# A change to a kernel

A Trainium2 kernel in raw Bass. Each change is traced through the code before it is run; then its result is given, and at the end why.

## The inputs

From the reference program:

~~~python
kernel_name = 'mk_decoder_preln_d1_seqx_r4_0e5453'
~~~

The reference program's inputs, by name, type and shape:

~~~text
x: float32 [8, 512, 256]
ctx_1024: float32 [8, 512, 256]
L0_attn_W_A: float32 [16, 256]
L0_attn_W_V: float32 [256, 256]
L0_attn_W_O: float32 [256, 256]
L0_attn_b_O: float32 [256]
L0_xattn_WK: float32 [256, 256]
L0_xattn_WV: float32 [256, 256]
L0_xattn_WQ: float32 [256, 256]
L0_ffn_router_w: float32 [256, 16]
L0_ffn_wg_r: float32 [16, 256, 64]
L0_ffn_wu_r: float32 [16, 256, 64]
L0_ffn_wd_r: float32 [16, 64, 256]
L0_ffn_wg_s: float32 [2, 256, 128]
L0_ffn_wu_s: float32 [2, 256, 128]
L0_ffn_wd_s: float32 [2, 128, 256]
~~~

## The kernel

This version passes the check below. Parts that the changes do not touch are left out, as marked.

~~~python
from contextlib import ExitStack
import concourse.bass as bass
from concourse import mybir
P = 128
ALU = mybir.AluOpType
ACT = mybir.ActivationFunctionType
AX = mybir.AxisListType
F32 = mybir.dt.float32
F16 = mybir.dt.float16
BF16 = mybir.dt.bfloat16
U32 = mybir.dt.uint32
I32 = mybir.dt.int32
B, S, E = 8, 512, 256
H, D = 16, 16
NE, MR = 16, 64
C = S // P
K2 = E // P
NSH = 2
PAIRS = NE * MR // P
MID = NSH + PAIRS
# ... lines 21 to 24 left out
SLOTS = 3
X_H = 256.0
X_W = 64.0
# ... lines 28 to 34 left out
X_MID = 16.0
TURNED = ["mix.0", "mix.1", "combT", "h2.0", "h2.1", "pt0", "pt1", "p0", "pt2", "p1", "pt3", "p2", "p3", "h3.0", "h3.1",
          "h1.0", "h1.1", "none"]
SCORE = ["z", "g0", "g1", "g2", "s0", "s1", "g3", "s2", "g4", "s3", "g5", "g6", "g7", "g8", "g9", "none"]
ROWS = ["logit", "v0", "v2", "u0", "o0", "o2", "u1", "u2", "u3", "u4", "u5", "u6", "u7", "u8", "u9", "none"]
AHEAD = 3
# ... lines 41 to 46 stand in the diff
        self.sem, self.per_round, self.before = sem, per_round, before
    def at(self, n, count):
        return n * self.per_round + (count + self.before)
class Banks:
    def __init__(self, order, banks, ready, taken):
        assert len(order) % 2 == 0
        self.order, self.banks = order, banks
        self.reached = {}
        n = len(order)
        self.ready, self.taken = Signal(ready, n, n), Signal(taken, n, n)
    def bank(self, use):
        return self.banks[self.order.index(use) % 2]
# ... lines 59 to 62 left out
    def is_taken(self, it, use):
        return self.taken.at(it, self.order.index(use) + 1)
    def is_free(self, it, use):
        return self.taken.at(it, self.order.index(use) - 1)
    def reach(self, eng, signal, it, use=None):
        key = (id(eng), signal is self.ready)
        at = self.reached.get(key, 0)
        to = len(self.order) if use is None else self.order.index(use)
        if to > at:
            eng.wait_ge(signal.sem, signal.at(it, at))
            eng.sem_inc(signal.sem, to - at)
        self.reached[key] = 0 if use is None else to + 1
# ... lines 75 to 77 left out
    def take(self, dve, it, use):
        self.reach(dve, self.taken, it, use)
# ... lines 80 to 86 left out
def decoder_layer(nc, x, xr, ctxT, wa, wv, wo, bo, wq, wk, wvx, rw, gu_s, wd_s, gu_r, wd_r, out):
    with ExitStack() as ctx:
        def sb(name, shape, dt=F32):
            return ctx.enter_context(nc.sbuf_tensor(name, shape, dt))
        def bank(name, shape=(P, 512), dt=F32):
            return ctx.enter_context(nc.psum_tensor(name, list(shape), dt))
        def sem(name):
            return ctx.enter_context(nc.semaphore(name))
        def sig(name, per_batch, before=0):
            return Signal(sem(name), per_batch, before)
# ... lines 97 to 105 left out
        w_d = sb("w_d", [P, 2, MID, E], F16)
# ... lines 107 to 126 left out
        toep = sb("toep", [P, 2, H, S], F16)
# ... lines 128 to 146 left out
        x_out = sb("x_out", [P, C, E])
# ... lines 148 to 152 left out
        l_shift = sb("l_shift", [P, C, NE])
        l_exp = sb("l_exp", [P, C, NE])
        e2_in = sb("e2_in", [P, C])
        e2 = sb("e2", [P, C])
# ... lines 157 to 164 left out
        combT = sb("combT", [NE, S])
        gated = sb("gated", [P, SLOTS, S])
        mid = sb("mid", [P, 2, SLOTS, S], F16)
# ... lines 168 to 192 left out
        staged, at = {}, 0
# ... lines 194 to 199 left out
                at += k * n
            staged[name] = flat.rearrange("p (k n) -> p k n", k=k)
        comb_rows = stage[:, 0:PAIRS * S].rearrange("p (q s) -> p q s", q=PAIRS)
# ... lines 203 to 208 stand in the diff
                  probT[:].rearrange("p a n (k e) -> p a (n k) e", e=E))]
        for n in range(3):
            q_v = [stage[:, 1024 * (2 * n + i):1024 * (2 * n + i + 1)].bitcast(F16) for i in range(2)]
# ... lines 212 to 214 left out
        turned = Banks(TURNED, [bank(f"turned{k}") for k in range(2)], sem("turned_ready"), sem("turned_taken"))
        score = Banks(SCORE, [bank(f"score{k}") for k in range(2)], sem("score_ready"), sem("score_taken"))
        rows = Banks(ROWS, [bank(f"rows{k}") for k in range(2)], sem("rows_ready"), sem("rows_taken"))
        wide = bank("wide", [P, 2, 512])
        comb_dram = nc.dram_tensor("comb_scratch", [NE, S], F32, kind="Internal").ap()
# ... lines 220 to 231 left out
        held = {eng.engine: sem(f"held_{n}") for n, eng in (("dve", nc.vector), ("pool", nc.gpsimd), ("sp", nc.sync))}
        x_loaded = sig("x_loaded", 16)
        xb_loaded = sig("xb_loaded", 16)
        c_loaded = [sem(f"c_loaded{n}") for n in range(B)]
        ctx_stored = [sem(f"ctx_stored{n}") for n in range(B)]
# ... lines 237 to 239 left out
        y_stored = sig("y_stored", 16, 16)
# ... lines 241 to 274 left out
        x_kept = sig("x_kept", 1, 1)
# ... lines 276 to 278 left out
        shifted = sig("shifted", 2)
        l_exped = sig("l_exped", 2)
        weighed = sig("weighed", 8)
        comb_stored = sig("comb_stored", 16)
        comb_loaded = [sig(f"comb_loaded{n}", 32) for n in range(2)]
        tanh_done = sig("tanh_done", MID)
        opened = sig("opened", PAIRS)
# ... lines 286 to 292 stand in the diff
            eng.sem_inc(held[eng.engine], 1)
        def backwards(row):
# ... lines 295 to 301 stand in the diff
                iteration(1, True, True, False, True)
            for it, c in CONTEXT_IN.items():
                iteration(it, True, True, True, True, c)
            with eng.Fori(2 + len(CONTEXT_IN), B - 1) as it:
# ... lines 306 to 312 stand in the diff
            return (pairs[n][1][:, half, 2 * (u - K2):2 * (u - K2) + 2].rearrange("p c e -> p (c e)"), X_VX / X_W)
        block = ctx.enter_context(nc.Block())
        @block.sync
        def _(sp):
            def load_x(b, turned_in=None):
                if turned_in is not None:
                    sp.wait_ge(turned.ready.sem, turned.is_ready(turned_in, "h1.1"))
                elif not isinstance(b, int) or b > 0:
                    sp.wait_ge(h1p_split.sem, h1p_split.at(b - 4, 1))
                sp.dma_start(x_in[:], xr[b].rearrange("(c p) e -> p c e", p=P)).then_inc(x_loaded.sem, 16)
            def load_residual(b):
                if not isinstance(b, int) or b > 0:
                    sp.wait_ge(rows.taken.sem, rows.is_taken(b, "o2"))
                sp.dma_start(x_bo[:], x[b].rearrange("(c p) e -> p c e", p=P)).then_inc(xb_loaded.sem, 16)
# ... lines 327 to 331 left out
            def move_h1(b):
                sp.wait_ge(rows.ready.sem, rows.is_ready(b - 1, "v2"))
# ... lines 334 to 336 left out
            def load_context(n):
                if n >= 2:
                    sp.wait_ge(c_split.sem, c_split.at(n - 2 if n < B - 1 else n - 1, K2))
                sp.dma_start(cT_ins[n], ctxT[n].rearrange("(k p) s -> p k s", p=P)).then_inc(c_loaded[n], 16)
            def store_context(n):
                sp.wait_ge(ctx_taken.sem, ctx_taken.at(n, UNITS))
                for dram, buf, inner in ((q_dram, pairs[n][0], "p a k s -> p (a k s)"),
                                         (v_dram, pairs[n][1], "p a c e -> p (a c e)")):
                    sp.dma_start(dram[n], buf.rearrange(inner)).then_inc(ctx_stored[n], 16)
            def fetch_context(it, b):
                if isinstance(b, int):
                    sp.wait_ge(ctx_stored[b], 32)
# ... lines 349 to 354 stand in the diff
                if name == "wk":
                    load_context(0)
                    sp.dma_start(b_o[:], bo.partition_broadcast(P)).then_inc(bo_loaded, 16)
                if name == "wo":
                    sp.wait_ge(const_made, 1)
                    sp.dma_start(z_dram.rearrange("b r s -> (b r) s")[:, 0:PAD].rearrange("(n p) s -> p n s", p=P),
# ... lines 361 to 363 left out
            def iteration(it, f, m, d, n, c=None):
                if m and d:
                    move_mix(it - 1)
                if f:
                    sp.wait_ge(z_split.sem, z_split.at(it, 1))
# ... lines 369 to 383 stand in the diff
                    load_residual(it)
                if f and m and not d:
                    load_context(4)
                    load_context(5)
                if f:
                    sp.wait_ge(z_stored.sem, z_stored.at(it, 16))
                    if not m:
                        sp.wait_ge(pads_stored, 16)
                    if m:
                        sp.wait_ge(mix_ready.sem, mix_ready.at(it - 1, 2))
                    for a in range(2):
                        src = z_dram[it, a * H:(a + 1) * H, PAD - P + 1:ZROW]
                        skewed = bass.AP(src.tensor, src.offset, [[1, P], [ZROW, H], [1, S]])
                        sp.dma_start(toep[:, a], skewed).then_inc(toep_loaded.sem, 16)
# ... lines 398 to 411 left out
                if c is not None:
                    store_context(c)
                    if c + 1 < B:
# ... lines 415 to 419 left out
                if d:
                    sp.wait_ge(y_taken.sem, y_taken.at(it - 2, 2))
                    sp.dma_start(out[it - 2].rearrange("(c p) e -> p c e", p=P), x_out[:]).then_inc(y_stored.sem, 16)
# ... lines 423 to 430 stand in the diff
            pool.memset(ident[:], 0.0).then_inc(const_made, 1)
            pool.memset(future[:], 0.0).then_inc(const_made, 1)
# ... lines 433 to 442 left out
            pool.sem_inc(x_kept.sem, 1)
            pool.sem_inc(mid_split.sem, MID)
            def reciprocal_deviation(b, n):
                hold(pool, aggr_done[n], aggr_done[n].at(b, 1))
                pool.tensor_scalar(var_eps[n][:], mean_var[n][:, :, 1], EPS, X_H ** -2, ALU.add,
# ... lines 448 to 457 stand in the diff
                for c in range(C):
                    last = pool.tensor_tensor(x_bo[:, c], x_bo[:, c], b_o[:], ALU.add)
# ... lines 460 to 465 left out
            def iteration(it, f, m, d, n, c=None):
                first = f and m and not d
                if f and not m:
                    part_context_columns(0)
                if m:
                    add_bias(it - 1)
                if c is not None:
                    part_context_columns(c)
                if d:
                    part_mid(it - 2, 0)
                if first:
                    part_context_columns(2)
                    part_context_columns(3)
                if m:
                    reciprocal_deviation(it - 1, 1)
                for j in range(MID):
                    if d and j:
                        part_mid(it - 2, j)
                    if f and not m and j == 2:
                        part_context_columns(1)
                    if first and j in (0, 2):
                        part_context_columns(4 + j // 2)
                    if n and j == (4 if d else 5 if m else 1):
                        reciprocal_deviation(it + 1, 0)
# ... lines 490 to 496 stand in the diff
            def part_weights(some):
                for i in some:
# ... lines 499 to 501 left out
                    act.activation(dst[:, 0, k, at], staged[name][:, k, at], ACT.Copy, scale=X_W).then_inc(w_hi, 1)
            def part_product():
                for k in range(K2):
                    act.wait_ge(qk_product, k + 1)
                    act.activation(w_qk[:, 0, k], wide[:, k, 0:E], ACT.Copy,
                                   scale=X_QK / (X_W * X_W * 16)).then_inc(qk_hi, 1)
            def part_turned(it, b, dst, hi, use):
                for k in range(K2):
                    act.wait_ge(turned.ready.sem, turned.is_ready(it, f"{use}.{k}"))
                    act.activation(dst[:, 0, k], turned.bank(f"{use}.{k}")[:], ACT.Copy).then_inc(hi.sem, 1)
            def part_h1(b):
# ... lines 513 to 515 left out
                act.activation(h1p[:, 0].rearrange("p k c e -> p c k e"), x_in[:].rearrange("p c (k e) -> p c k e", k=K2),
                               ACT.Copy).then_inc(h1p_hi.sem, 1)
# ... lines 518 to 525 left out
            def part_values(it, b, c):
                act.wait_ge(rows.ready.sem, rows.is_ready(it, f"v{c}"))
                act.activation(val[:, 0, c:c + 2].rearrange("p c e -> p (c e)"), rows.bank(f"v{c}")[:], ACT.Copy,
                               scale=X_V / (X_H * X_W)).then_inc(val_hi.sem, 1)
            def part_context_columns(n):
# ... lines 531 to 533 left out
                for k in range(K2):
                    act.activation(cTs[n % 2][:, 0, k], cT_ins[n][:, k], ACT.Copy).then_inc(c_hi.sem, 1)
            def part_context(n, units):
                if n in SAME_PAIR and 0 in units:
                    act.wait_ge(ctx_stored[SAME_PAIR[n]], 32)
                for u in units:
                    act.wait_ge(ctx_ready.sem, ctx_ready.at(n, u + 1))
                    dst, scale = context_unit(n, u, 0)
                    act.activation(dst, wide[:, u % 2], ACT.Copy, scale=scale).then_inc(ctx_hi.sem, 1)
            def exp_scores(it, b, c):
                act.wait_ge(score_maxed.sem, score_maxed.at(b, c + 1))
                n = P * (c + 1)
                act.activation(prob[:, c % 2, 0:n], score.bank(f"s{c}")[:, 0:n], ACT.Exp, bias=s_bias[:, c:c + 1],
                               scale=1 / (X_Q * X_H), accum_out=s_sum[:, c:c + 1]).then_inc(prob_ready.sem, 1)
            def part_prob(it, b, c):
                act.wait_ge(turned.ready.sem, turned.is_ready(it, f"pt{c}"))
# ... lines 550 to 563 stand in the diff
                act.wait_ge(score.taken.sem, score.is_taken(b, "z"))
                act.activation(z_parts[:, 0], z_exp[:], ACT.Copy, scale=z_rsum[:]).then_inc(z_hi.sem, 1)
            def keep_x(b):
                act.wait_ge(h_ready[2].sem, h_ready[2].at(b, 2))
                act.wait_ge(y_stored.sem, y_stored.at(b, 0))
                act.activation(x_out[:], x_res[:], ACT.Copy).then_inc(x_kept.sem, 1)
            def z_powers(b):
                act.wait_ge(z_maxed.sem, z_maxed.at(b, 2))
                act.activation(z_exp[:], backwards(score.bank("z")[0:H, :]), ACT.Exp, bias=z_bias[:],
                               scale=D ** -0.5 / (X_H * X_W), accum_out=z_sum[:]).then_inc(z_exped.sem, 1)
            def iteration(it, f, m, d, n, c=None):
# ... lines 575 to 577 left out
                    part_weights(range(10, 12))
                    part_context(1, (2, 3))
                    part_weights(range(12, len(pieces)))
# ... lines 581 to 589 stand in the diff
                for g in range(K2):
                    if first:
                        take_first_mix(g)
                    elif m:
# ... lines 594 to 651 left out
                if d:
                    part_mid(it - 2, MID - 1)
                if n and d:
                    z_powers(it + 1)
                elif n:
                    part_turned(it, it + 1, h1T, h1T_hi, "h1")
            part_weights(range(EARLY))
            part_turned(-1, 0, h1T, h1T_hi, "h1")
            part_product()
# ... lines 661 to 667 stand in the diff
            for banks in (score, rows):
                dve.sem_inc(banks.taken.sem, len(banks.order))
            for n in range(3):
                dve.sem_inc(h_ready[n].sem, 1)
            dve.sem_inc(y_taken.sem, 4)
            def part_weights(some):
                for i in some:
# ... lines 675 to 677 left out
                    dve.scalar_tensor_tensor(dst[:, 1, k, at], staged[name][:, k, at], X_W, dst[:, 0, k, at],
                                             ALU.mult, ALU.subtract).then_inc(w_lo, 1)
            def part_product():
                for k in range(K2):
                    dve.wait_ge(qk_hi, k + 1)
                    dve.scalar_tensor_tensor(w_qk[:, 1, k], wide[:, k, 0:E], X_QK / (X_W * X_W * 16), w_qk[:, 0, k],
                                             ALU.mult, ALU.subtract).then_inc(qk_lo, 1)
# ... lines 685 to 694 left out
            def normalise(b, it, n, src, dst):
                if n:
                    dve.wait_ge(turned.ready.sem, turned.was_ready(it, f"h{n + 1}.1"))
# ... lines 698 to 726 left out
            def part_values(it, b, c):
                rows.take(dve, it, f"v{c}")
                dve.wait_ge(val_hi.sem, val_hi.at(b, c // 2 + 1))
                dve.scalar_tensor_tensor(val[:, 1, c:c + 2].rearrange("p c e -> p (c e)"), rows.bank(f"v{c}")[:],
                                         X_V / (X_H * X_W), val[:, 0, c:c + 2].rearrange("p c e -> p (c e)"),
                                         ALU.mult, ALU.subtract).then_inc(rows.taken.sem, 1)
# ... lines 733 to 739 left out
            def score_max(it, b, c):
                score.take(dve, it, f"s{c}")
                dve.wait_ge(score.ready.sem, score.is_ready(it, f"s{c}"))
# ... lines 743 to 745 left out
                dve.tensor_scalar(s_bias[:, c:c + 1], s_nmax[:, c:c + 1], 1 / (X_Q * X_H), None,
                                  ALU.mult).then_inc(score_maxed.sem, 1)
            def score_sum(it, b, c):
                dve.wait_ge(prob_ready.sem, prob_ready.at(b, c + 1))
                dve.tensor_scalar(s_scaled[:, c:c + 1], s_sum[:, c:c + 1], X_P * X_VX, None,
                                  ALU.mult).then_inc(prob_scaled.sem, 1)
                dve.wait_ge(prob_scaled.sem, prob_scaled.at(b, c + 1))
                dve.reciprocal(s_rsum[:, c:c + 1], s_scaled[:, c:c + 1]).then_inc(score.taken.sem, 1)
            def part_prob(it, b, c):
                turned.take(dve, it, f"pt{c}")
                dve.wait_ge(probT_hi.sem, probT_hi.at(b, c + 1))
                n = P * (c + 1)
                dve.scalar_tensor_tensor(probT[:, 1, c % 2, 0:n], turned.bank(f"pt{c}")[:, 0:n], X_P,
                                         probT[:, 0, c % 2, 0:n], ALU.mult, ALU.subtract).then_inc(turned.taken.sem, 1)
            def attended(it, c):
                turned.take(dve, it, f"p{c}")
                dve.wait_ge(score.taken.sem, score.is_taken(it, f"s{c}"))
# ... lines 763 to 792 stand in the diff
                dve.tensor_scalar(logit[:], rows.bank("logit")[:, 0:C * NE].rearrange("p (c e) -> p c e", c=C),
                                  1 / (X_H * X_W), None, ALU.mult).then_inc(rows.taken.sem, 1)
                hold(dve, rows.taken, rows.is_taken(it, "logit"))
                for c in range(C):
                    last = dve.max(top[:, c], logit[:, c])
                last.then_inc(topped.sem, 1)
                hold(dve, topped, topped.at(b, 1))
                for c in range(C):
                    last = dve.max_index(top_i[:, c], top[:, c], logit[:, c])
                last.then_inc(top_found.sem, 1)
                dve.tensor_tensor(e2_in[:], top[:, :, 1], top[:, :, 0], ALU.subtract).then_inc(shifted.sem, 1)
                dve.tensor_tensor(l_shift[:], logit[:], top[:, :, 0:1].to_broadcast([P, C, NE]),
                                  ALU.subtract).then_inc(shifted.sem, 1)
                dve.wait_ge(top_found.sem, top_found.at(b, 1))
                dve.tensor_copy(top_f[:], top_i[:, :, 0:2]).then_inc(weighed.sem, 1)
            def z_invert(b):
                dve.wait_ge(z_exped.sem, z_exped.at(b, 1))
                dve.tensor_scalar(z_scaled[:], z_sum[:], 1 / X_Z, None, ALU.mult).then_inc(z_summed.sem, 1)
                dve.wait_ge(z_summed.sem, z_summed.at(b, 1))
                dve.reciprocal(z_rsum[:], z_scaled[:]).then_inc(score.taken.sem, 1)
# ... lines 813 to 816 left out
            def weigh(b):
                dve.wait_ge(l_exped.sem, l_exped.at(b, 2))
                dve.reduce_sum(l_sum[:], l_exp[:], AX.X).then_inc(weighed.sem, 1)
                dve.tensor_scalar(w_one[:], e2[:], 1.0, None, ALU.add).then_inc(weighed.sem, 1)
                dve.wait_ge(weighed.sem, weighed.at(b, 3))
                dve.scalar_tensor_tensor(w_den[:], l_sum[:], 1e-9, w_one[:], ALU.mult, ALU.add).then_inc(weighed.sem, 1)
                dve.wait_ge(weighed.sem, weighed.at(b, 4))
                dve.reciprocal(w_1[:], w_den[:]).then_inc(weighed.sem, 1)
                dve.wait_ge(weighed.sem, weighed.at(b, 5))
                dve.tensor_tensor(w_2[:], w_1[:], e2[:], ALU.mult).then_inc(weighed.sem, 1)
            def combine(b):
                dve.wait_ge(weighed.sem, weighed.at(b, 6))
                for c in range(C):
                    dve.tensor_scalar(comb1[:, c], expert_no[:], top_f[:, c, 0:1], w_1[:, c:c + 1],
                                      ALU.is_equal, ALU.mult)
                    last = dve.tensor_scalar(comb2[:, c], expert_no[:], top_f[:, c, 1:2], w_2[:, c:c + 1],
                                             ALU.is_equal, ALU.mult)
                last.then_inc(weighed.sem, 1)
                dve.wait_ge(weighed.sem, weighed.at(b, 7))
                dve.tensor_tensor(comb[:], comb1[:], comb2[:], ALU.add).then_inc(weighed.sem, 1)
            def take_comb(it):
                turned.take(dve, it, "combT")
                dve.wait_ge(turned.ready.sem, turned.is_ready(it, "combT"))
                dve.tensor_copy(combT[:], turned.bank("combT")[0:NE, :]).then_inc(turned.taken.sem, 1)
# ... lines 841 to 846 left out
            def iteration(it, f, m, d, n, c=None):
# ... lines 848 to 855 left out
                if d:
                    turned.take(dve, it, "combT")
                    route(it, it - 2)
                if f and (not d or c == 6):
                    z_max(it)
                if f and not first and (not d or c == 6):
# ... lines 862 to 873 stand in the diff
                    part_mix(it - 1, 0)
                if d:
                    combine(it - 2)
# ... lines 877 to 897 left out
                if m:
                    dve.wait_ge(x_biased.sem, x_biased.at(it - 1, 1))
                    dve.wait_ge(x_kept.sem, x_kept.at(it - 2, 1))
                    for k in range(0, C, 2):
                        rows.take(dve, it, f"o{k}")
                        dve.wait_ge(rows.ready.sem, rows.is_ready(it, f"o{k}"))
                        dve.scalar_tensor_tensor(x_res[:, k:k + 2],
                                                 rows.bank(f"o{k}")[:].rearrange("p (c e) -> p c e", c=2),
                                                 1 / (X_MIX * X_W), x_bo[:, k:k + 2], ALU.mult,
                                                 ALU.add).then_inc(rows.taken.sem, 1)
# ... lines 908 to 964 left out
                if not d:
                    for banks in (score, rows):
                        banks.reach(dve, banks.taken, it)
                else:
                    rows.reach(dve, rows.taken, it)
                if m:
                    part_turned(it, it - 1, h3T, h3T_hi, "h3")
                if n and d:
                    score.reach(dve, score.taken, it)
                    z_max(it + 1)
                elif n:
                    part_turned(it, it + 1, h1T, h1T_hi, "h1")
# ... lines 977 to 988 stand in the diff
            part_weights(range(2, EARLY))
            part_turned(-1, 0, h1T, h1T_hi, "h1")
            turned.reach(dve, turned.taken, -1)
# ... lines 992 to 998 stand in the diff
            for banks in (score, rows):
                pe.sem_inc(banks.ready.sem, len(banks.order))
            pe.wait_ge(const_made, 9)
            def turn(it, use, src):
                for k in range(K2):
                    turned.fill(pe, it, f"{use}.{k}")
                    for c in range(C):
                        last = pe.transpose(turned.bank(f"{use}.{k}")[:, P * c:P * c + P], src[:, c, P * k:P * k + P],
                                            ident[:])
                    last.then_inc(turned.ready.sem, 1)
            def turn_halves(it, use, src, made, b):
# ... lines 1010 to 1012 left out
                for c in range(C):
                    if c % 2 == 0:
                        pe.wait_ge(made.sem, made.at(b, c // 2 + 1))
                    for k in range(K2):
                        last = pe.transpose(turned.bank(f"{use}.{k}")[:, P * c:P * c + P], src[:, c, P * k:P * k + P],
                                            ident[:])
                        if c == C - 1:
                            last.then_inc(turned.ready.sem, 1)
            def project(it, use, src, w):
# ... lines 1022 to 1027 left out
                last.then_inc(rows.ready.sem, 1)
# ... lines 1029 to 1071 left out
            def z_product(b):
# ... lines 1073 to 1076 left out
                last.then_inc(score.ready.sem, 1)
            def toeplitz(it, b, g):
                if g == 0:
                    pe.wait_ge(toep_loaded.sem, toep_loaded.at(b, 32))
                    pe.wait_ge(rows.taken.sem, rows.is_taken(it - 1, "v2"))
                pe.wait_ge(y_taken.sem, y_taken.at(b, g - 3))
# ... lines 1083 to 1090 left out
            def scores(it, c):
                n = P * (c + 1)
                to = score.bank(f"s{c}")
# ... lines 1094 to 1097 left out
                pe.matmul(to[:, n - P:n], ident16[:], future[:], start=False, stop=True,
                          skip_group_check=True).then_inc(score.ready.sem, 1)
            def turn_probs(it, b, c):
                turned.fill(pe, it, f"pt{c}")
                pe.wait_ge(prob_ready.sem, prob_ready.at(b, c + 1))
                for t in range(c + 1):
                    last = pe.transpose(turned.bank(f"pt{c}")[:, P * t:P * t + P], prob[:, c % 2, P * t:P * t + P],
                                        ident[:])
                last.then_inc(turned.ready.sem, 1)
            def attend(it, c):
                turned.fill(pe, it, f"p{c}")
                pe.wait_ge(turned.taken.sem, turned.is_taken(it, f"pt{c}"))
                for t in range(c + 1):
# ... lines 1111 to 1119 stand in the diff
                                            parts(w_gu, k, slice(2 * P * j + at, 2 * P * j + at + P)),
                                            parts(h3T, k, slice(None)), start=(k == 0), stop=(k == K2 - 1))
                    last.then_inc(banks.ready.sem, 1)
            def turn_comb(it):
                turned.fill(pe, it, "combT")
                pe.wait_ge(weighed.sem, weighed.at(it - 2, 8))
# ... lines 1126 to 1142 stand in the diff
                    z_product(it)
                if f and d:
                    project(it, "v0", h1T, w_v)
                if m:
                    pe.wait_ge(ctx_taken.sem, ctx_taken.at(1 if first else 5 if c == 6 else 6 if c == 7 else B - 1, UNITS))
# ... lines 1148 to 1158 left out
                if d and m:
                    turn_comb(it)
                if d:
                    gate_up(it, 0)
                if m:
                    project_mix(it, first)
                if c is not None:
# ... lines 1166 to 1183 stand in the diff
                    turn_halves(it, "h2", h2, h_ready[1], it - 1)
                if d and m:
                    down(it - 2, 1)
                if m:
# ... lines 1188 to 1190 left out
                    pe.wait_ge(turned.taken.sem, turned.is_taken(it, "h2.1"))
                    scores(it, 0)
                    scores(it, 1)
                for j in range(AHEAD, MID):
# ... lines 1195 to 1206 left out
                    if first and j in CONTEXT_AT:
                        context(*CONTEXT_AT[j])
                    if d and m and j <= C:
# ... lines 1210 to 1217 stand in the diff
                    down(it - 2, MID - 3)
                if n and d:
                    score.reach(pe, score.ready, it)
                    pe.wait_ge(h1T_moved.sem, h1T_moved.at(it - 2, 16))
                    z_product(it + 1)
                elif n:
                    pe.wait_ge(h_ready[0].sem, h_ready[0].at(it + 1, 2))
# ... lines 1225 to 1231 stand in the diff
                if d:
# ... lines 1233 to 1241 stand in the diff
            pe.wait_ge(w_lo, EARLY)
            for n in range(K2):
                for k in range(K2):
                    last = three_passes(pe, wide[:, n, 0:E], parts(w_q, k, slice(P * n, P * n + P)),
                                        parts(w_k, k, slice(None)), start=(k == 0), stop=(k == K2 - 1))
# ... lines 1247 to 1249 left out
            iteration(0, True, False, False, True)
            iteration(1, True, True, False, True)
            pe.wait_ge(w_lo, len(pieces))
            for it, c in CONTEXT_IN.items():
                iteration(it, True, True, True, True, c)
            with pe.Fori(2 + len(CONTEXT_IN), B - 1) as it:
# ... lines 1256 to 1262 stand in the diff
    import numpy as np
    import concourse.bacc as bacc
# ... lines 1265 to 1293 left out
~~~

## The check

Each version is built for the chip and then run in the instruction-level simulator with its race detector on. The run must end, and the outputs must be finite and agree with the reference within bounds. A version can fail by a data race, a semaphore race, a deadlock, NaN or inf, wrong values, a read of memory that it has not written, or a refusal by the build. The simulator fills memory that was never written with NaN and refuses most reads of bytes that still belong to an earlier tile. The race detector takes semaphore waits and drains, with what follows from them, as order. Queue order serves between TensorE's matmuls and transposes, except in the row-tile case below; on another engine it does not order a compute instruction's write after an earlier compute instruction's read, whatever the distance. It also counts as data races, when nothing orders them, two engines on one PSUM bank and 32-partition quadrant, reads included; two matmuls from different row tiles of one tiling mode into one bank and quadrant; and two Pool instructions in which different Q7 cores both read or both write the same 16 partitions, the cores being counted from each operand's start partition. A wait on an engine's compute instruction covers its earlier compute instructions. Most reads of SBUF or PSUM bytes last written under another tensor's name are refused, padding included.

## Change 1, to the kernel above

~~~diff
--- before.py
+++ after.py
@@ -41,6 +41,7 @@
 CONTEXT_AT = {4: (3, (0, 1)), 5: (3, (2, 3)), 6: (4, (0, 1)), 7: (4, (2, 3)), 8: (5, (0, 1, 2, 3))}
 SAME_PAIR = {5: 2, 6: 4, 7: 6}
 CONTEXT_IN = {2: 6, 3: 7}
+LATE_AFTER = {5: (2,), 6: (3,), 7: (4, 5), 8: (6, 7), 9: (8, 9)}
 UNITS = 4
 class Signal:
     def __init__(self, sem, per_round, before=0):
@@ -203,6 +204,7 @@
         cT_ins = 4 * [cT_in[:], mid[:].rearrange("p a j s -> p (a j s)").bitcast(F32)[:, 0:K2 * S]
                   .rearrange("p (k s) -> p k s", k=K2)]
         cT_ins[7] = cT_in[:]
+        toep_flat = toep[:].rearrange("p a h s -> p (a h s)")
         cTs = [cT[:], w_q_k[:].rearrange("p w a k e -> p (w a k e)").rearrange("p (a k s) -> p a k s", a=2, k=K2)]
         pairs = [(qT[:], vx[:]),
                  (mixT_by_k[:].rearrange("p k a s -> p (k a s)").rearrange("p (a k s) -> p a k s", a=2, k=K2),
@@ -286,7 +288,7 @@
         gated_done = sig("gated_done", MID)
         mid_hi = sig("mid_hi", MID)
         mid_split = sig("mid_split", MID, MID)
-        y_ready = sig("y_ready", 1)
+        y_ready = sig("y_ready", 2)
         y_taken = sig("y_taken", 2, 4)
         def hold(eng, signal, value):
             eng.wait_ge(signal.sem, value)
@@ -295,7 +297,7 @@
             return row.rearrange("p (c t) -> p c t", t=P)[:, :, ::-1]
         def parts(t, *index):
             return [t[(slice(None), a, *index)] for a in range(2)]
-        def iterations(eng, iteration, start=1):
+        def iterations(eng, iteration, finish, start=1):
             if start <= 0:
                 iteration(0, True, False, False, True)
             if start <= 1:
@@ -306,7 +308,16 @@
                 iteration(it, True, True, True, True)
             iteration(B - 1, True, True, True, False)
             iteration(B, False, True, True, False)
-            iteration(B + 1, False, False, True, False)
+            finish(B + 1, B - 1)
+        def gate_slot(j, late):
+            if late and j >= NSH:
+                return toep_flat[:, 0:PAIRS * 2 * S].bitcast(F32)[:, (j - NSH) * S:(j - NSH + 1) * S]
+            return gated[:, j % SLOTS]
+        def mid_slot(j, half, late):
+            if late and j >= NSH:
+                at = PAIRS * 2 * S + ((j - NSH) * 2 + half) * S
+                return toep_flat[:, at:at + S]
+            return mid[:, half, j % SLOTS]
         def context_unit(n, u, half):
             if u < K2:
                 return pairs[n][0][:, half, u], X_Q / X_QK
@@ -349,6 +360,22 @@
                 sp.wait_ge(turned.ready.sem, turned.is_ready(it, "p3"))
                 sp.dma_start(qT[:].rearrange("p a k s -> p (a k s)"), q_dram[b]).then_inc(ctx_loaded.sem, 16)
                 sp.dma_start(vx[:].rearrange("p a c e -> p (a c e)"), v_dram[b]).then_inc(ctx_loaded.sem, 16)
+            def spread_comb(it, b):
+                sp.wait_ge(turned.taken.sem, turned.is_taken(it, "combT"))
+                sp.dma_start(comb_dram, combT[:]).then_inc(comb_stored.sem, 16)
+                sp.wait_ge(comb_stored.sem, comb_stored.at(b, 16))
+                for at in range(0, PAIRS, PAIRS // 2):
+                    for g in range(2):
+                        rows_of = bass.AP(comb_dram.tensor, comb_dram.offset + (2 * at + g) * S,
+                                          [[0, MR], [2 * S, PAIRS // 2], [1, S]])
+                        sp.dma_start(comb_rows[MR * g:MR * g + MR, at:at + PAIRS // 2], rows_of)\
+                            .then_inc(comb_loaded[2 * at // PAIRS].sem, 16)
+            def finish(it, b):
+                spread_comb(it, b)
+                for g in range(2):
+                    sp.wait_ge(y_taken.sem, y_taken.at(b, g + 1))
+                    sp.dma_start(out[b, 2 * P * g:2 * P * g + 2 * P].rearrange("(c p) e -> p c e", p=P),
+                                 x_out[:, 2 * g:2 * g + 2]).then_inc(y_stored.sem, 16)
             load_x(0)
             for n, (name, src, _, _, _) in enumerate(loads):
                 sp.dma_start(staged[name], src.rearrange("(k p) n -> p k n", p=P)).then_inc(w_loaded[n], 16)
@@ -369,15 +396,7 @@
                     sp.dma_start(z_dram[it, :, PAD:ZROW].rearrange("(a h) s -> h a s", a=2),
                                  z_parts[:]).then_inc(z_stored.sem, 16)
                 if d:
-                    sp.wait_ge(turned.taken.sem, turned.is_taken(it, "combT"))
-                    sp.dma_start(comb_dram, combT[:]).then_inc(comb_stored.sem, 16)
-                    sp.wait_ge(comb_stored.sem, comb_stored.at(it - 2, 16))
-                    for at in range(0, PAIRS, PAIRS // 2):
-                        for g in range(2):
-                            rows_of = bass.AP(comb_dram.tensor, comb_dram.offset + (2 * at + g) * S,
-                                              [[0, MR], [2 * S, PAIRS // 2], [1, S]])
-                            sp.dma_start(comb_rows[MR * g:MR * g + MR, at:at + PAIRS // 2], rows_of)\
-                                .then_inc(comb_loaded[2 * at // PAIRS].sem, 16)
+                    spread_comb(it, it - 2)
                 if d and n:
                     load_x(it + 1, 1 if c == 6 else None)
                 if f and d:
@@ -423,8 +442,8 @@
             iteration(0, True, False, False, True)
             iteration(1, True, True, False, True)
             sp.wait_ge(w_lo, len(pieces))
-            iterations(sp, iteration, 2)
-            sp.wait_ge(y_stored.sem, y_stored.at(B, 0))
+            iterations(sp, iteration, finish, 2)
+            sp.wait_ge(y_stored.sem, y_stored.at(B, 16))
         @block.gpsimd
         def _(pool):
             pool.memset(zeros16[:], 0.0).then_inc(const_made, 1)
@@ -448,10 +467,13 @@
                                    ALU.mult).then_inc(eps_added[n].sem, 1)
                 pool.wait_ge(eps_added[n].sem, eps_added[n].at(b, 1))
                 pool.tensor_tensor(rstd[n][:], var_eps[n][:], minus_half[:], ALU.pow).then_inc(rstd_done[n].sem, 1)
-            def part_mid(b, j):
+            def part_mid(b, j, late=False):
                 pool.wait_ge(mid_hi.sem, mid_hi.at(b, j + 1))
-                pool.tensor_tensor(mid[:, 1, j % SLOTS], gated[:, j % SLOTS], mid[:, 0, j % SLOTS],
+                pool.tensor_tensor(mid_slot(j, 1, late), gate_slot(j, late), mid_slot(j, 0, late),
                                    ALU.subtract).then_inc(mid_split.sem, 1)
+            def finish(it, b):
+                for j in range(MID):
+                    part_mid(b, j, late=True)
             def add_bias(b):
                 pool.wait_ge(bo_loaded, 16)
                 pool.wait_ge(xb_loaded.sem, xb_loaded.at(b, 16))
@@ -490,7 +512,7 @@
                     if m and j == (8 if first else 6):
                         reciprocal_deviation(it - 1, 2)
             reciprocal_deviation(0, 0)
-            iterations(pool, iteration, 0)
+            iterations(pool, iteration, finish, 0)
         @block.scalar
         def _(act):
             act.sem_inc(y_stored.sem, 16)
@@ -550,14 +572,31 @@
                 n = P * (c + 1)
                 act.activation(probT[:, 0, c % 2, 0:n], turned.bank(f"pt{c}")[:, 0:n], ACT.Copy,
                                scale=X_P).then_inc(probT_hi.sem, 1)
-            def tanh(it, b, j):
-                act.wait_ge(mid_split.sem, mid_split.at(b, j + 1 - SLOTS))
+            def tanh(it, b, j, late=False):
+                if not late or j < NSH:
+                    act.wait_ge(mid_split.sem, mid_split.at(b, j + 1 - SLOTS))
                 act.wait_ge(score.ready.sem, score.is_ready(it, f"g{j}"))
-                act.activation(gated[:, j % SLOTS], score.bank(f"g{j}")[:], ACT.Tanh,
+                act.activation(gate_slot(j, late), score.bank(f"g{j}")[:], ACT.Tanh,
                                scale=0.5 / (X_H * X_W)).then_inc(tanh_done.sem, 1)
-            def part_mid(b, j):
+            def part_mid(b, j, late=False):
                 act.wait_ge(gated_done.sem, gated_done.at(b, j + 1))
-                act.activation(mid[:, 0, j % SLOTS], gated[:, j % SLOTS], ACT.Copy).then_inc(mid_hi.sem, 1)
+                act.activation(mid_slot(j, 0, late), gate_slot(j, late), ACT.Copy).then_inc(mid_hi.sem, 1)
+            def powers(b):
+                act.wait_ge(shifted.sem, shifted.at(b, 2))
+                act.activation(e2[:], e2_in[:], ACT.Exp).then_inc(l_exped.sem, 1)
+                act.activation(l_exp[:], l_shift[:], ACT.Exp).then_inc(l_exped.sem, 1)
+            def finish(it, b):
+                powers(b)
+                tanh(it, b, 0, late=True)
+                keep_x(b)
+                tanh(it, b, 1, late=True)
+                part_mid(b, 0, late=True)
+                tanh(it, b, 2, late=True)
+                part_mid(b, 1, late=True)
+                for j in range(AHEAD, MID):
+                    tanh(it, b, j, late=True)
+                    for i in LATE_AFTER.get(j, ()):
+                        part_mid(b, i, late=True)
             def part_z(b):
                 if not isinstance(b, int) or b > 0:
                     act.wait_ge(z_stored.sem, z_stored.at(b, 0))
@@ -581,9 +620,7 @@
                 if f and d and c != 6:
                     part_z(it)
                 if d:
-                    act.wait_ge(shifted.sem, shifted.at(it - 2, 2))
-                    act.activation(e2[:], e2_in[:], ACT.Exp).then_inc(l_exped.sem, 1)
-                    act.activation(l_exp[:], l_shift[:], ACT.Exp).then_inc(l_exped.sem, 1)
+                    powers(it - 2)
                 if f and not first and (not d or c == 6):
                     z_powers(it)
                     part_z(it)
@@ -661,7 +698,7 @@
             part_weights(range(EARLY, MIDDLE))
             part_context_columns(0)
             iteration(0, True, False, False, True)
-            iterations(act, iteration)
+            iterations(act, iteration, finish)
         @block.vector
         def _(dve):
             turned.begin(dve, turned.taken, "h1.0")
@@ -763,30 +800,59 @@
                 dve.wait_ge(turned.ready.sem, turned.is_ready(it, f"p{c}"))
                 dve.scalar_tensor_tensor(x_res[:, c], turned.bank(f"p{c}")[:, 0:E], s_rsum[:, c:c + 1], x_res[:, c],
                                          ALU.mult, ALU.add).then_inc(turned.taken.sem, 1)
-            def open_gate(it, b, j):
-                to = gated[:, j % SLOTS]
+            def open_gate(it, b, j, late=False):
+                to = gate_slot(j, late)
                 score.take(dve, it, f"g{j}")
                 rows.take(dve, it, f"u{j}")
                 dve.wait_ge(tanh_done.sem, tanh_done.at(b, j + 1))
                 dve.scalar_tensor_tensor(to, to, 1.0, score.bank(f"g{j}")[:], ALU.add,
                                          ALU.mult).then_inc(score.taken.sem, 1)
                 dve.wait_ge(score.taken.sem, score.is_taken(it, f"g{j}"))
-                if j >= NSH:
+                if j >= NSH and not late:
                     loaded = comb_loaded[2 * (j - NSH) // PAIRS]
                     dve.wait_ge(loaded.sem, loaded.at(b, 32))
                     dve.tensor_tensor(to, to, comb_rows[:, j - NSH], ALU.mult).then_inc(opened.sem, 1)
-            def pass_gate(it, b, j):
-                to = gated[:, j % SLOTS]
-                if j >= NSH:
+            def pass_gate(it, b, j, late=False):
+                to = gate_slot(j, late)
+                if j >= NSH and not late:
                     dve.wait_ge(opened.sem, opened.at(b, j - NSH + 1))
                 dve.wait_ge(rows.ready.sem, rows.is_ready(it, f"u{j}"))
                 dve.scalar_tensor_tensor(to, to, X_MID / (2 * (X_H * X_W) ** 2), rows.bank(f"u{j}")[:], ALU.mult,
                                          ALU.mult).then_inc(rows.taken.sem, 1)
+                if j >= NSH and late:
+                    return
                 dve.wait_ge(rows.taken.sem, rows.is_taken(it, f"u{j}"))
                 dve.sem_inc(gated_done.sem, 1)
-            def gate(it, b, j):
-                open_gate(it, b, j)
-                pass_gate(it, b, j)
+            def weigh_gate(it, b, j):
+                loaded = comb_loaded[2 * (j - NSH) // PAIRS]
+                dve.wait_ge(loaded.sem, loaded.at(b, 32))
+                dve.wait_ge(rows.taken.sem, rows.is_taken(it, f"u{j}"))
+                to = gate_slot(j, True)
+                dve.tensor_tensor(to, to, comb_rows[:, j - NSH], ALU.mult).then_inc(gated_done.sem, 1)
+            def gate(it, b, j, late=False):
+                open_gate(it, b, j, late)
+                pass_gate(it, b, j, late)
+            def add_y(b):
+                dve.wait_ge(x_kept.sem, x_kept.at(b, 1))
+                for g in range(2):
+                    dve.wait_ge(y_ready.sem, y_ready.at(b, g + 1))
+                    dve.scalar_tensor_tensor(
+                        x_out[:, 2 * g:2 * g + 2], wide[:, g].rearrange("p (c e) -> p c e", c=2),
+                        1 / (X_MID * X_W), x_out[:, 2 * g:2 * g + 2], ALU.mult, ALU.add).then_inc(y_taken.sem, 1)
+            def finish(it, b):
+                turned.take(dve, it, "combT")
+                route(it, b)
+                gate(it, b, 0, late=True)
+                score.take(dve, it, "g1")
+                rows.take(dve, it, "u1")
+                weigh(b)
+                combine(b)
+                take_comb(it)
+                for j in range(1, MID):
+                    gate(it, b, j, late=True)
+                    for i in LATE_AFTER.get(j, ()):
+                        weigh_gate(it, b, i)
+                add_y(b)
             def route(it, b):
                 rows.take(dve, it, "logit")
                 dve.wait_ge(rows.ready.sem, rows.is_ready(it, "logit"))
@@ -862,12 +928,6 @@
                     z_invert(it)
                 if f and not first:
                     part_z(it)
-                if d and not m:
-                    score.take(dve, it, "g0")
-                    rows.take(dve, it, "u0")
-                    gate(it, it - 2, 0)
-                    score.take(dve, it, "g1")
-                    rows.take(dve, it, "u1")
                 if d:
                     weigh(it - 2)
                 if d and m:
@@ -977,12 +1037,7 @@
                 for banks in (turned, score) if d and not n else (turned,):
                     banks.reach(dve, banks.taken, it)
                 if d:
-                    dve.wait_ge(x_kept.sem, x_kept.at(it - 2, 1))
-                    dve.wait_ge(y_ready.sem, y_ready.at(it - 2, 1))
-                    for g in range(2):
-                        dve.scalar_tensor_tensor(
-                            x_out[:, 2 * g:2 * g + 2], wide[:, g].rearrange("p (c e) -> p c e", c=2),
-                            1 / (X_MID * X_W), x_out[:, 2 * g:2 * g + 2], ALU.mult, ALU.add).then_inc(y_taken.sem, 1)
+                    add_y(it - 2)
             x_statistics(0)
             part_weights(range(2))
             normalise(0, -1, 0, x_in, x_in)
@@ -992,7 +1047,7 @@
             part_product()
             part_weights(range(EARLY, MIDDLE))
             iteration(0, True, False, False, True)
-            iterations(dve, iteration)
+            iterations(dve, iteration, finish)
         @block.tensor
         def _(pe):
             turned.begin(pe, turned.ready, "h1.0")
@@ -1111,9 +1166,9 @@
                     last = three_passes(pe, turned.bank(f"p{c}")[:, 0:E], parts(probT, c % 2, slice(P * t, P * t + P)),
                                         parts(vx, t, slice(None)), start=(t == 0), stop=(t == c))
                 last.then_inc(turned.ready.sem, 1)
-            def gate_up(it, j):
+            def gate_up(it, j, late=False):
                 halves = ((0, score, f"g{j}"), (P, rows, f"u{j}"))
-                for at, banks, use in halves[::-1] if j == AHEAD else halves:
+                for at, banks, use in halves[::-1] if j == AHEAD and not late else halves:
                     banks.fill(pe, it, use)
                     for k in range(K2):
                         last = three_passes(pe, banks.bank(use)[:],
@@ -1126,17 +1181,38 @@
                 for c in range(C):
                     last = pe.transpose(turned.bank("combT")[0:NE, P * c:P * c + P], comb[:, c], ident[:])
                 last.then_inc(turned.ready.sem, 1)
-            def down(b, j):
+            def down(b, j, late=False):
                 pe.wait_ge(mid_split.sem, mid_split.at(b, j + 1))
+                halves = [mid_slot(j, a, late) for a in range(2)]
                 for c in range(C):
                     last = three_passes(pe, wide[:, c // 2, E * (c % 2):E * (c % 2) + E],
-                                        parts(mid, j % SLOTS, slice(P * c, P * c + P)), parts(w_d, j, slice(None)),
+                                        [half[:, P * c:P * c + P] for half in halves], parts(w_d, j, slice(None)),
                                         start=(j == 0 and c % 2 == 0), stop=(j == MID - 1), skip_group_check=True)
-                if j == MID - 1:
-                    last.then_inc(y_ready.sem, 1)
+                    if j == MID - 1 and c % 2:
+                        last.then_inc(y_ready.sem, 1)
+            def finish(it, b):
+                gate_up(it, 0, late=True)
+                gate_up(it, 1, late=True)
+                gate_up(it, 2, late=True)
+                turn_comb(it)
+                pe.wait_ge(y_taken.sem, y_taken.at(b, 0))
+                down(b, 0, late=True)
+                gate_up(it, 3, late=True)
+                gate_up(it, 4, late=True)
+                down(b, 1, late=True)
+                gate_up(it, 5, late=True)
+                gate_up(it, 6, late=True)
+                down(b, 2, late=True)
+                gate_up(it, 7, late=True)
+                down(b, 3, late=True)
+                gate_up(it, 8, late=True)
+                down(b, 4, late=True)
+                gate_up(it, 9, late=True)
+                for j in range(5, MID):
+                    down(b, j, late=True)
             def iteration(it, f, m, d, n, c=None):
                 first = f and m and not d
-                if d and (not f or c == 6):
+                if c == 6:
                     logits(it)
                 if f and (not d or c == 6):
                     pe.wait_ge(turned.taken.sem, turned.is_taken(it - 1, "h1.1"))
@@ -1166,18 +1242,12 @@
                     context(c, range(UNITS))
                 if d:
                     gate_up(it, 1)
-                if d and not m:
-                    turn_comb(it)
-                    pe.wait_ge(y_taken.sem, y_taken.at(it - 2, 0))
-                    down(it - 2, 0)
                 if d and m:
                     if c is not None:
                         pe.wait_ge(ctx_taken.sem, ctx_taken.at(c, UNITS))
                     down(it - 2, 0)
                 if d:
                     gate_up(it, 2)
-                if d and not m:
-                    down(it - 2, 1)
                 if first:
                     context(2, range(UNITS))
                 if m:
@@ -1210,8 +1280,6 @@
                         down(it - 2, j - 1)
                     if d and (C + 1 if m else AHEAD) < j < MID - 1:
                         down(it - 2, j - 2)
-                if d and not m:
-                    down(it - 2, MID - 3)
                 if m:
                     turn_halves(it, "h3", h3, h_ready[2], it - 1)
                 if d and m:
@@ -1225,7 +1293,7 @@
                     turn(it, "h1", x_in)
                 if d:
                     down(it - 2, MID - 2)
-                if n and d:
+                if d:
                     turned.reach(pe, turned.ready, it)
                     rows.reach(pe, rows.ready, it)
                     logits(it + 1)
@@ -1233,9 +1301,11 @@
                     down(it - 2, MID - 1)
                 if f and not m:
                     context(1, range(UNITS))
-                if not (n and d):
+                if not d:
                     for banks in (turned, rows, score):
                         banks.reach(pe, banks.ready, it)
+                elif not n:
+                    score.reach(pe, score.ready, it)
             pe.wait_ge(h_ready[0].sem, h_ready[0].at(0, 2))
             turn(-1, "h1", x_in)
             turned.reach(pe, turned.ready, -1)
@@ -1256,7 +1326,7 @@
                 iteration(it, True, True, True, True)
             iteration(B - 1, True, True, True, False)
             iteration(B, False, True, True, False)
-            iteration(B + 1, False, False, True, False)
+            finish(B + 1, B - 1)
 def kernel(x, ctx_1024, L0_attn_W_A, L0_attn_W_V, L0_attn_W_O, L0_attn_b_O, L0_xattn_WK, L0_xattn_WV,
            L0_xattn_WQ, L0_ffn_router_w, L0_ffn_wg_r, L0_ffn_wu_r, L0_ffn_wd_r, L0_ffn_wg_s, L0_ffn_wu_s,
            L0_ffn_wd_s):
~~~

### Trace

1. Hunks in order.
   - `LATE_AFTER` table.
   - `toep_flat`, a view of `toep`.
   - `y_ready` goes from 1 to 2 per batch.
   - `iterations` ends with `finish(B + 1, B - 1)`; `gate_slot` and `mid_slot` are added.
   - SP: `spread_comb` is factored out, `finish` stores `out` in two halves, and the last `y_stored` wait is raised.
   - Pool: `part_mid(late)` and `finish`.
   - ACT: `tanh`/`part_mid` late forms, `powers`, `finish`.
   - DVE: late gates, `weigh_gate`, `add_y`, `finish`; the `d and not m` block is removed.
   - PE: `gate_up`/`down` late forms, `finish`; `logits(it + 1)` now runs at the end of every d iteration; the `d and not m` blocks are removed.

2. View sizes. MID = 2 + 8 = 10. `toep` holds 2*16*512 = 16384 F16 per partition. Gate slots use the first 8*2*512 = 8192 F16, that is 4096 F32, and j=9 ends at 8*512 = 4096. Mid slots start at 8192; j=9, half 1 starts at 8192 + 15*512 = 15872 and ends at 16384. The regions are disjoint and inside the tensor, F32 starts are 4-byte aligned, and the name stays `toep`. No allocation grows.

3. Can ACT overwrite `toep` while PE still reads it? The SP load of `toep` sits under `if f`, so the last load is in iteration B-1, and PE waits `toep_loaded.at(b, 32)` before reading. Late `tanh` with j>=2 waits `score.is_ready(B+1, "g2")`, a PE increment after all of iteration B. A wait on PE covers its earlier matmuls, so DMA write and Toeplitz reads are both ordered.

4. Do slots 0 and 1 of `gated`/`mid` still belong to batch 6? Batch 6, j=9 uses slot 0. `tanh(0)` waits mid_split 7*10 + (-2+10) = 78, which covers only j=0..7 of batch 6. However, PE runs `down(it - 2, MID - 1)` in iteration B, waiting mid_split 80, before `gate_up(it, 0)` in `finish`. The g0 wait therefore covers Pool's and ACT's j=9 work too. `mid` slot 0 is written only after `gated_done`, downstream of that wait. Closed.

5. The `rows` and `score` counts in `finish`, PE against DVE. Lines 59 to 62 and 75 to 86 are partly left out; `fill` is taken from its printed companions `reach` and `is_free`.
   - g0 (index 1) needs score taken 0 of this round; DVE's `score.reach` closes iteration B under `d and not n`, before `add_y`.
   - u0 (index 3) needs 2: `route` gives 1, `rows.take("u0")` adds 2, before the tanh wait.
   - g1 needs 1, given by `score.take("g0")`. u1 (index 6) needs 5; `rows.take(dve, it, "u1")` after gate 0 lifts 4 to 6.
   - g2 needs 2 (g0 taken); u2 (index 7) needs 6, already there. PE thus reaches `turn_comb` without gate 1.
   - The second `rows.take("u1")` finds reached 7 and adds nothing.

6. Does `turn_comb` meet a cycle? `combT` (index 2) needs turned taken 1; DVE's first `turned.take` added 2. `weighed.at(7, 8)` comes from `combine`, which needs `l_exped` from `powers`, ACT's first act in `finish`. `take_comb` then copies, and SP's `spread_comb` follows. The earlier `comb_dram` readers and `combT` store are covered, since DVE waited on both `comb_loaded` for batch 6 before this `combT` count. Earlier `comb_rows` reads by DVE are covered by the same taken wait.

7. Middle trips. `down(0)` needs mid_split 81: gate 0, `part_mid(0)` on ACT after `tanh(1)`, then Pool. g3 (index 6) needs 5: g2 taken is 4, and `score.take("g3")` lifts it to 6 before waiting for tanh. g4 (index 8) needs 7, which is g3; g5 needs 9, g4; g6 (index 11) needs 10, given by `take("g5")` covering s3 plus one wait on g4. u4 needs 8, u2. `down(2)` needs `weigh_gate(2)`, after DVE gate 5, and ACT's `part_mid(2)` after `tanh(5)`; PE has already issued gates 5 and 6. `down(3)` needs gate 6, `down(4)` gate 7; both are issued first. `gate_up(9)` follows `down(4)`, and DVE's `weigh_gate(4)` follows gate 7, not gate 9. Downs 5 to 9 follow all gates. No cycle.

8. Are late read-after-write steps on DVE held? `open_gate` waits g_j's taken; `weigh_gate` waits `rows.is_taken(it, f"u{j}")` and `comb_loaded[2 * (j - NSH) // PAIRS]` (0 for j=2..5, 1 for 6..9). `gated_done` rises by two `sem_inc`, then eight completion increments in order 2..9, as `LATE_AFTER` lists them. ACT's `j + 1` waits match. The product is the same factors in another order, so values hold to rounding.

9. `y_ready`. PE increments after c=1 and c=3 of j=9, so 2 per batch; `add_y` waits g+1. `wide` spans two 2 KiB banks, and c=0,1 fill bank 0. DVE can read bank 0 while PE writes bank 1; the Trainium skill's PSUM page states that collisions are per bank and quadrant, so different banks are clean. `down(7, 0)` waits y_taken 7*2+4 = 18, which is 4 + 7*2 once batch 6 is added. The next Toeplitz waits still count `y_taken`, unchanged.

10. Stores. `keep_x(7)` waits y_stored 7*16+16 = 128, the total after batch 6, before `x_out` is rewritten. Final increments: 128 + 32 = 160; `at(B, 16)` = 128+16+16 = 160. The skill's DMA page warns about two DMAs sharing one semaphore, but the only wait after them is for the full sum. Each half waits y_taken 19 and 20, and its columns 2g:2g+2 match rows 256g onward. `add_y` waits x_kept 9 = 1 + 8.

11. `logits` moved earlier. c==6 is iteration 2, the first d iteration, whose predecessor issued none. Iterations 2..B now issue logits for 3..B+1, one each; `finish` issues none. In B-1 and B, PE reaches the end of `turned` and `rows` first, as in the n-and-d path, and `score.reach` follows under `elif not n`. The logits bank needs `u9` taken, and h3T needs `part_turned`; DVE issues both before `add_y`, which is what waits for PE's last `down`. The inner wait of `logits` is left out.

12. Removed blocks belonged only to the f=False, m=False iteration, and `finish` repeats their waits: y_taken before `down(0)`, mid_split per j, comb loads. Operands: Pool touches only SBUF; ACT and DVE read one PSUM operand each; all start at partition 0.

13. Forecast: nothing printed fails. The riskiest access is late `tanh` writing over `toep`, and `act.wait_ge(score.ready.sem, score.is_ready(it, f"g{j}"))` closes it. The residual risk is in the left-out `fill` and `logits` lines.

Verdict before the run: it passes the check (chance of passing: 86 in 100).

### Result

The version passed the check.

## Why change 1 passed

A near version deadlocked:

~~~text
DeadlockException: Deadlock detected!
simulate(): machine quiescent with 62 timeline(s) still parked — deadlock:
  core 0 I-1492: parked on SemWait { wait: SyncWait { sync_type: semaphore, id: 102, ant_name: Some("score_ready"), wait_mode: sem_ge_imm, wait_value: Some(164), wait_reg: None }, receive_overhead_ns: 8 }
  core 0 I-340: parked on SemWait { wait: SyncWait { sync_type: semaphore, id: 101, ant_name: Some("turned_taken"), wait_mode: sem_ge_imm, wait_value: Some(183), wait_reg: None }, receive_overhead_ns: 0 }
[cut]
~~~

From that version to this one:

~~~diff
--- before.py
+++ after.py
@@ -844,4 +844,6 @@
                 route(it, b)
                 gate(it, b, 0, late=True)
+                score.take(dve, it, "g1")
+                rows.take(dve, it, "u1")
                 weigh(b)
                 combine(b)
~~~

The easiest place to break is the ring between PE and DVE at the start of `finish`. PE issues `gate_up` 0, 1 and 2 before `turn_comb(it)`, while DVE runs `take_comb(it)` before gate 1.

By the code, `u1` has index 6 in `ROWS`, and `is_free` asks for taken count 5 of the round. After `route` and gate 0 DVE has brought it only to 4. `rows.take(dve, it, "u1")`, placed before `weigh(b)`, adds the two unused entries `o0` and `o2` and brings it to 6, which also frees `u2`. The neighbouring `score.take(dve, it, "g1")` adds nothing to the count: `g1` has index 2, and reached is already 2.

The near version lacks both lines. Its message fits: `score_ready` 164 = 9*16 + 16 + 4 is `g2`, the wait of `tanh(it, b, 2, late=True)`, and `turned_taken` 183 = 9*18 + 18 + 3 is `combT`, the wait in `spread_comb`. PE therefore never delivered `g2`, and DVE never took `combT`. PE's own wait is likely the one for `u1`; that entry is in the cut part, and `fill` is left out.

The rule comes from the code: a skipped use must be counted as taken before any wait that depends on a PE fill that needs that count. The removed `d and not m` block held the same two takes.

The trace in hindsight. Step 5 decided it: it found that `rows.take(dve, it, "u1")` after gate 0 "lifts 4 to 6", and that PE then reaches `turn_comb` without gate 1. The near run confirms that this line is needed. Step 6 closed the other half of the ring, and step 7 the later trips.



Step 5 inferred `fill` from `is_free` and `reach`, and step 11 left the inner wait of `logits` open. The pass settles both for the simulator: no deadlock or race followed. It also settles the reuse of `toep` (step 3) and the 160 of the last `y_stored` wait (step 10) there. The chip was not run.

To carry over. When a tail is rewritten so that one engine runs ahead through a shared order of bank uses, compute for each fill the taken count it needs. Check that the other engine credits the skipped uses in that count before any wait of its own that depends on that fill.
